# A change to a kernel

A Trainium2 kernel in Tile for eight cores. Each change is traced through the code before it is run; then its result is given, and at the end why.

## The inputs

From the reference program:

~~~python
kernel_name = 'mk_conv_preact_d2_conv_nhwc768_6defe4'
~~~

The reference program's inputs, by name, type and shape, before any split over the cores:

~~~text
x: bfloat16 [1, 48, 48, 768]
L0_conv_qkv_w: bfloat16 [2304, 768]
L0_conv_qkv_b: bfloat16 [2304]
L0_conv_proj_w: bfloat16 [768, 768]
L0_conv_proj_b: bfloat16 [768]
L0_conv_rel_pos_h: bfloat16 [95, 64]
L0_conv_rel_pos_w: bfloat16 [95, 64]
L0_conv_lora_q_A: bfloat16 [4, 768]
L0_conv_lora_q_B: bfloat16 [768, 4]
L0_conv_lora_k_A: bfloat16 [4, 768]
L0_conv_lora_k_B: bfloat16 [768, 4]
L0_conv_lora_v_A: bfloat16 [4, 768]
L0_conv_lora_v_B: bfloat16 [768, 4]
L1_conv_decay: bfloat16 [12, 2304, 2304]
L1_conv_Wq: bfloat16 [768, 768]
L1_conv_bq: bfloat16 [768]
L1_conv_Wk: bfloat16 [768, 768]
L1_conv_bk: bfloat16 [768]
L1_conv_Wv: bfloat16 [768, 768]
L1_conv_bv: bfloat16 [768]
L1_conv_Wo: bfloat16 [768, 768]
L1_conv_bo: bfloat16 [768]
~~~

## The kernel

This version passes the check below. Parts that the changes do not touch are left out, as marked.

~~~python
import contextlib
import ml_dtypes
import numpy as np
import concourse.bass as bass
import concourse.tile as tile
from concourse import mybir
F32 = mybir.dt.float32
BF = mybir.dt.bfloat16
F16 = mybir.dt.float16
AF = mybir.ActivationFunctionType
ALU = mybir.AluOpType
AX = mybir.AxisListType
PSUM = bass.MemoryType.PSUM
PE = mybir.EngineType.PE
GROUPS = [list(range(8))]
# ... lines 16 to 21 stand in the diff
        "L1_conv_Wq": (HG, None),
        "L1_conv_Wk": (HG, None),
        "L1_conv_Wv": (HG, None),
        "L1_conv_bq": (HG,),
        "L1_conv_bk": (HG,),
        "L1_conv_bv": (HG,),
        "L0_conv_lora_q_B": (HG, None),
        "L0_conv_lora_k_B": (HG, None),
        "L0_conv_lora_v_B": (HG, None),
    }
def _tables():
# ... lines 33 to 41 left out
    k1 = np.zeros((64, N), np.float16)
    k1[(m // 48) % 16, m] = 1.0
    selw = np.zeros((95, 48, 64), np.float32)
# ... lines 45 to 50 left out
    k1[32] = 1.0
# ... lines 52 to 55 left out
    jj = np.zeros((8, 2), np.float32)
# ... lines 57 to 60 left out
def kernel(tc, ins, outs):
    nc = tc.nc
    V, A, T, G, S = nc.vector, nc.scalar, nc.tensor, nc.gpsimd, nc.sync
    pid = S.partition_id()
    gp = G.partition_id()
    hg, jj = gp // 2, gp % 2
    sj = pid % 2
    tabs = {k: nc.inline_tensor(v, name="tab_" + k) for k, v in _tables().items()}
    x_in = ins["x"].rearrange("o h w c -> (o h w) c")
    out = outs[0].rearrange("o h w c -> (o h w) c")
    UN = [(0, u * 384) for u in range(6)] + [(1, u * 384) for u in range(3)]
    es = contextlib.ExitStack()
    es2 = contextlib.ExitStack()
    with es:
        C = es.enter_context(tc.tile_pool(name="cst", bufs=1))
        DR = es.enter_context(tc.tile_pool(name="dram", bufs=1, space=bass.MemoryType.DRAM))
        D0 = es.enter_context(tc.tile_pool(name="dec0", bufs=1))
        psa = es.enter_context(tc.tile_pool(name="psa", bufs=3, space=PSUM))
        psb = es.enter_context(tc.tile_pool(name="psb", bufs=2, space=PSUM))
        psv = es.enter_context(tc.tile_pool(name="psv", bufs=1, space=PSUM))
        QA = C.tile([128, 3, N], F16, name="QA")
        QB = C.tile([128, 3, H], F16, name="QB")
        KA = C.tile([128, N], F16, name="KA")
        KB = C.tile([128, N], F16, name="KB")
        VA = C.tile([128, 18, 128], F16, name="VA")
        VB = C.tile([128, 18, 128], F16, name="VB")
        pT0 = C.tile([128, 6, 768], BF, name="pT0")
        pT1 = C.tile([128, 6, 768], BF, name="pT1")
        w1raw = C.tile([128, 6, 384], BF, name="w1raw")
        send = C.tile([128, 8, 288], F16, name="send")
        rec = C.tile([128, 8, 288], F16, name="rec")
        xown = C.tile([128, 6, 288], BF, name="xown")
        gind = C.tile([128, 192], F32, name="gind")
# ... lines 94 to 108 stand in the diff
        epst = C.tile([32, 1], F32, name="epst")
        V.memset(epst[:], 1e-5)
        ejunk = C.tile([32, 1], F32, name="ejunk")
        A.activation(ejunk[:], epst[:], AF.Sqrt)
        def stats_to_scale(pool, mv, tag):
            ps = psv.tile([128, 512], F32, name="av", tag="av")
            for ct in range(6):
                T.matmul(ps[0:32, 0:2], lhsT=gind[:, ct * 32 : ct * 32 + 32], rhs=mv[:, ct, :], start=ct == 0, stop=ct == 5)
            g = pool.tile([32, 2], F32, name="g" + tag)
# ... lines 118 to 123 left out
            ps2 = psv.tile([128, 512], F32, name="av", tag="av")
            for ct in range(6):
                T.matmul(ps2[:, 2 * ct : 2 * ct + 2], lhsT=gindT[:, ct * 128 : ct * 128 + 128], rhs=g[:], start=True, stop=True)
            pv = ps2[:, 0:12].rearrange("p (t k) -> p t k", k=2)
            rstd = pool.tile([128, 6], F32, name="rstd" + tag)
            V.tensor_copy(rstd[:], pv[:, :, 1])
            rstd8 = pool.tile([128, 6], F32, name="rstd8" + tag)
            V.tensor_scalar(out=rstd8[:], in0=pv[:, :, 1], scalar1=0.125, scalar2=None, op0=ALU.mult)
            mean16 = pool.tile([128, 6], F16, name="mean16" + tag)
            V.tensor_copy(mean16[:], pv[:, :, 0])
            return rstd, rstd8, mean16
        def scale_w(w16, raw, rstd, rstd8):
            for ct in range(6):
                wr = raw(ct).rearrange("p (s f) -> p s f", s=3)
# ... lines 138 to 167 stand in the diff
                cc.remote_dma_broadcast_einops(rec[:], send[:], remote_sem=sem, rearrange="R p S f -> S p R f")
                cc.wait_inc(sem, 16, acquire=[rec[:]])
            O = pool.tile([128, 6, 288], F16, name="O" + tag)
            Ov = O[:].rearrange("p (q t) f -> p q t f", q=2)
            rv = rec[:].rearrange("p (q h j) f -> p q h j f", q=2, h=2)
            V.tensor_copy(Ov[0:64, :, 0:2, :], rv[0:64, :, 0])
            A.activation(Ov[64:128, :, 1:3, :], rv[0:64, :, 1], AF.Copy)
            V.tensor_tensor(out=Ov[0:64, :, 2, :], in0=rv[64:128, :, 1, 0, :], in1=rv[64:128, :, 1, 1, :], op=ALU.add)
            V.tensor_tensor(out=Ov[64:128, :, 0, :], in0=rv[64:128, :, 0, 0, :], in1=rv[64:128, :, 0, 1, :], op=ALU.add)
            return O
        def finish_unit(av, hd, n0, pool, copy):
            avs = pool.tile([65, 384], F32, name="avs")
            hl = pool.tile([128, 2, 3], BF, name="hl")
            rinv = pool.tile([128, 3], F32, name="rinv")
            def f1():
                copy(avs[:], av[0:65, 0:384])
            def f2():
                ps = psa.tile([128, 512], F32, name="a", tag="a")
                for t in range(3):
                    T.matmul(ps[:, t : t + 1], lhsT=avs[64:65, t * 128 : t * 128 + 128], rhs=onef[64:65, :], start=True, stop=True)
                V.reciprocal(rinv[:], ps[:, 0:3])
                V.tensor_copy(hl[:, 0, :], rinv[:])
                V.tensor_tensor(out=hl[:, 1, :], in0=rinv[:], in1=hl[:, 0, :], op=ALU.subtract)
            def f3():
                ps = psa.tile([128, 512], F32, name="a", tag="a")
                for t in range(3):
                    for e in range(2):
                        T.matmul(ps[0:64, t * 128 : t * 128 + 128], lhsT=hl[:, e, t : t + 1].broadcast_to([128, 64]), rhs=ident[:], start=e == 0, stop=e == 1)
                a = n0
                while a < n0 + 384:
                    r = a // 288
                    b = min(n0 + 384, (r + 1) * 288)
                    sl = slice(a - n0, b - n0)
                    if hd == 0:
                        V.tensor_tensor(out=send[0:64, r, a - r * 288 : b - r * 288], in0=avs[0:64, sl], in1=ps[0:64, sl], op=ALU.mult)
                    else:
                        for q in range(2):
                            V.scalar_tensor_tensor(out=send[64:128, r + 4 * q, a - r * 288 : b - r * 288], in0=avs[0:64, sl], scalar=jsel[0:64, q : q + 1], in1=ps[0:64, sl], op0=ALU.mult, op1=ALU.mult)
                    a = b
            return f1, f2, f3
        P2 = es2.enter_context(tc.tile_pool(name="p2", bufs=2))
        later = []
        def tick():
            for e in list(later):
                e[0] -= 1
                if e[0] < 0:
                    later.remove(e)
                    e[1]()
        def passA(u):
            hd, n0 = UN[u]
            Q, Kk = (QA, KA) if hd == 0 else (QB, KB)
            neg = P2.tile([128, 4], F16, name="neg", bufs=3)
            pms = {}
            def mk(t, c):
                def f():
                    if c == 0:
                        pms[t] = P2.tile([128, 6], F32, name="pm", bufs=3)
                    ps = psa.tile([128, 512], F32, name="a", tag="a")
                    T.matmul(ps[:, 0:384], lhsT=Q[:, c // 2, n0 + t * 128 : n0 + t * 128 + 128], rhs=Kk[:, c * 384 : c * 384 + 384], start=True, stop=True)
                    V.tensor_reduce(out=pms[t][:, c : c + 1], in_=ps[:, 0:384], axis=AX.X, op=ALU.max)
                    if c == 5:
                        V.tensor_reduce(out=neg[:, t : t + 1], in_=pms[t][:], axis=AX.X, op=ALU.max, negate=True)
# ... lines 230 to 237 left out
        def passB(u):
            hd, n0 = UN[u]
            Q, Kk, Vv = (QA, KA, VA) if hd == 0 else (QB, KB, VB)
            avt, Es = {}, {}
            def mkB(g):
                def f():
                    ps = psb.tile([128, 2, 512], F32, name="b", tag="b")
                    for i in range(2):
                        m = 2 * g + i
                        T.matmul(ps[:, i, 0:384], lhsT=Kk[:, m * 128 : m * 128 + 128], rhs=Q[:, m // 6, n0 : n0 + 384], start=True, stop=True)
                    E = P2.tile([128, 2, 384], F16, name="E", bufs=3)
                    A.activation(E[:], ps[:, :, 0:384], AF.Exp)
                    Es[g] = E
                return f
            def mkV(g):
                def f():
                    if g == 0:
                        avt[0] = psv.tile([128, 512], F32, name="av", tag="av")
                    av = avt[0]
                    for i in range(2):
                        m = 2 * g + i
                        T.matmul(av[:, 0:384], lhsT=Vv[:, m, :], rhs=Es[g][:, i, :], start=m == 0, stop=m == 17)
# ... lines 260 to 266 stand in the diff
        stream = []
        for u in range(9):
            steps, fin = passA(u)
            for i, s in enumerate(steps):
                stream.append((s, None))
            stream.append((None, fin))
        order = []
        pend = []
        for s, fin in stream:
# ... lines 276 to 282 left out
                pend.append([fin, 2])
        for fin, _ in pend:
            order.append([fin])
        it = iter(order)
        def take(n):
            for _ in range(n):
                for f in next(it, []):
                    f()
        with tc.tile_pool(name="p0", bufs=1) as P0:
# ... lines 292 to 297 stand in the diff
            G.dma_start(wn[64:128], wv[bass.ds(hg * 192 + 64, 64)])
            G.dma_start(ident[:], tabs["ident"][:])
            la = P0.tile([4, 3, 768], BF, name="la")
            lbn = P0.tile([128, 3, 4], BF, name="lbn")
            for s, nm in enumerate("qkv"):
                G.dma_start(la[:, s, :], ins[f"L0_conv_lora_{nm}_A"][:, :])
                lb_in = ins[f"L0_conv_lora_{nm}_B"]
                G.dma_start(lbn[0:64, s, :], lb_in[bass.ds(jj * 128, 64), :])
                G.dma_start(lbn[64:128, s, :], lb_in[64:128, :])
            G.dma_start(gind[:], tabs["gind"][:])
            G.dma_start(gindT[:], tabs["gindT"][:])
            bqkv = P0.tile([128, 3], BF, name="bqkv")
# ... lines 310 to 323 stand in the diff
            G.dma_start(rhb[:], ins["L0_conv_rel_pos_h"][bass.ds(jj * 24, 71), :])
            rev = P0.tile([95, 95], BF, name="rev")
            G.dma_start(rev[:], tabs["rev"][:])
# ... lines 327 to 341 stand in the diff
            RT = P0.tile([64, 2, 112], F16, name="RT")
            HT = P0.tile([64, 72, 96], F16, name="HT")
            V.memset(RT[:], 0.0)
            lbT = P0.tile([4, 3, 128], BF, name="lbT")
            psl = psv.tile([128, 1024], BF, name="avb", tag="av")
            for s in range(3):
                T.transpose(psl[0:4, s * 128 : s * 128 + 128], lbn[:, s, :], ident[:])
            V.tensor_scalar(out=lbT[:].rearrange("p s f -> p (s f)"), in0=psl[0:4, 0:384], scalar1=0.25, scalar2=None, op0=ALU.mult)
            wps = []
            for ct in range(6):
                if ct < 4:
                    if ct % 2 == 0:
                        pw = psb.tile([128, 2, 512], F32, name="b", tag="b")
                    ps = pw[:, ct % 2, :]
                else:
                    ps = psa.tile([128, 512], F32, name="a", tag="a")[:]
                for s in range(3):
# ... lines 359 to 369 stand in the diff
            V.tensor_copy(RT[:, 0, 0:95], ps[0:64, 0:95])
            V.tensor_copy(RT[:, 1, 0:71], ps[0:64, 96:167])
            for hd, (nr, hoff, o) in enumerate(((48, 47, 0), (24, 23, 48))):
                rt = RT[:, hd, :]
                win = bass.AP(rt.tensor, rt.offset + hoff - (nr - 1), [list(rt.ap[0]), [1, nr], [16, 3], [1, 32]])
                G.tensor_copy(HT[:, o : o + nr].rearrange("p h (v i) -> p h v i", v=3), win)
            mv = P0.tile([128, 6, 2], F32, name="mv")
            for ct in range(6):
                if ct in (1, 3):
                    A.activation(qbf[:], xT[:, ct, :], AF.Copy, accum_out=mv[:, ct, 0:1])
                    A.activation(qbf[:], xT[:, ct, :], AF.Square, accum_out=mv[:, ct, 1:2])
                    V.tensor_scalar(out=mv[:, ct, :], in0=mv[:, ct, :], scalar1=1.0 / N, scalar2=None, op0=ALU.mult)
                    continue
                st = P0.tile([128, 6, 6], F32, name="bst", tag="bst", bufs=2)
                for c in range(6):
                    V.bn_stats(out=st[:, c, :], in_=xT[:, ct, c * 384 : c * 384 + 384])
                V.bn_aggr(out=mv[:, ct, :], in_=st[:])
                m2 = P0.tile([128, 1], F32, name="m2", tag="m2", bufs=2)
                V.tensor_tensor(out=m2[:], in0=mv[:, ct, 0:1], in1=mv[:, ct, 0:1], op=ALU.mult)
# ... lines 389 to 396 stand in the diff
                for b in range(nb):
                    for ct in range(6):
                        T.matmul(ps[:, b, 0:384], lhsT=w16[:, ct, s * 128 : s * 128 + 128], rhs=xT[:, ct, c0 + b * 384 : c0 + b * 384 + 384], start=ct == 0, stop=ct == 5)
                lo, hi = ps[0:64, 0:nb, 0:384], ps[64:128, 0:nb, 0:384]
                def view(t):
                    return t[:, c0 : c0 + nb * 384].rearrange("p (b n) -> p b n", b=nb)
# ... lines 403 to 408 stand in the diff
            def rel_w(hd, Q, nr):
                qw = Q[0:64, 0, :].rearrange("p (h w) -> p w h", w=48)
                qo = Q[64:128, 0, :].rearrange("p (h w) -> p w h", w=48)
                per = 480 // nr
                for w0 in range(0, 48, per):
                    nw = min(per, 48 - w0)
                    ps = psa.tile([128, 512], F32, name="a", tag="a")
                    for i in range(nw):
                        T.matmul(ps[64:128, i * nr : (i + 1) * nr], lhsT=DT[:, w0 + i, :], rhs=qw[:, w0 + i, :], start=True, stop=True)
                    V.tensor_copy(qo[:, w0 : w0 + nw, :], ps[64:128, 0 : nw * nr].rearrange("p (w h) -> p w h", h=nr))
                V.tensor_copy(Q[64:128, 1, :], Q[64:128, 0, :])
                V.tensor_copy(Q[64:128, 2, :], Q[64:128, 0, :])
            def rel_h(hd, Q, nr):
                for h0 in range(0, nr, 10):
                    nh = min(10, nr - h0)
                    ps = psa.tile([128, 512], F32, name="a", tag="a")
                    for i in range(nh):
                        h = h0 + i
                        T.matmul(ps[0:96, i * 48 : i * 48 + 48], lhsT=HT[:, 48 * hd + nr - 1 - h, :], rhs=Q[0:64, 0, h * 48 : h * 48 + 48], start=True, stop=True)
                    A.activation(Hs[:, h0 * 48 : (h0 + nh) * 48], ps[0:96, 0 : nh * 48], AF.Copy)
# ... lines 429 to 436 stand in the diff
                    G.dma_start(QB[0:64, v, :], qbf[64:128, bass.ds(jj * H, H)])
                qk_chunk(1, 0, 2)
                rel_w(0, QA, 48)
                qk_chunk(1, 768, 2)
# ... lines 441 to 456 stand in the diff
                m = (2 * g + i) * 128
# ... lines 458 to 479 stand in the diff
            S.dma_start_transpose(pT0[:, kt, :], ins["L0_conv_proj_w"][:, kt * 128 : kt * 128 + 128])
        for kt in range(6):
            S.dma_start_transpose(pT1[:, kt, :], ins["L1_conv_Wo"][:, kt * 128 : kt * 128 + 128])
        for kt in range(6):
# ... lines 484 to 490 stand in the diff
                    d = ST.tile([128, 2, H], BF, name="stg")
                    for i in range(2):
                        m = (2 * g + i) * 128
                        rows = src[q0 : q0 + H, m : m + 128] if q0 is not None else src[bass.ds(sj * H, H), m : m + 128]
                        S.dma_start_transpose(d[:, i, :], rows)
# ... lines 496 to 508 stand in the diff
                            prev()
                        tick()
                        prev = Vs[g]
# ... lines 512 to 522 stand in the diff
            a0 = (u % 3) * 384
            avt, Es, Ps = {}, {}, {}
            def mkB(g):
                def f():
                    ps = psb.tile([128, 2, 512], F32, name="b", tag="b")
                    for i in range(2):
# ... lines 529 to 537 stand in the diff
            def mkV(g):
                def f():
                    if g == 0:
                        avt[0] = psv.tile([128, 512], F32, name="av", tag="av")
                    av = avt[0]
                    for i in range(2):
                        m = 2 * g + i
                        T.matmul(av[0:64, 0:384], lhsT=Vv[:, m, 0:64], rhs=Ps[g][:, i, :], start=m == 0, stop=m == 17)
                        T.matmul(av[64:128, 0:384], lhsT=Vv[:, m, 64:128], rhs=Es[g][:, i, :], start=m == 0, stop=m == 17)
# ... lines 547 to 553 stand in the diff
            x1T = X1.tile([128, 6, 8, 288], F16, name="x1T")
            w1T = X1.tile([128, 6, 384], F16, name="w1T")
            O = exchange_heads(X1, "0")
            st = X1.tile([128, 2, 2, 6], F32, name="st1")
            for h in range(2):
                for o2 in range(3):
                    ps = psb.tile([128, 2, 512], F32, name="b", tag="b")
                    for e in range(2):
# ... lines 562 to 565 left out
                        sq = X1.tile([128, 144], F32, name="sq", tag="sq", bufs=2)
                        A.activation(sq[:], x1own[:, ot, h * 144 : h * 144 + 144], AF.Square, accum_out=st[:, h, 1, ot : ot + 1])
            stall = X1.tile([128, 8, 24], F32, name="stall")
            with tc.collective(replica_groups=GROUPS, shared_outs=[x1T[:], stall[:]], sems=3) as cc:
                s0, s1, s2 = cc.sems
                cc.remote_dma_broadcast_einops(x1T[:, :, :, 0:144], x1own[:, :, 0:144], remote_sem=s0, repeat="R p a f -> S p a R f")
                cc.remote_dma_broadcast_einops(stall[:], st[:].rearrange("p h a b -> p (h a b)"), remote_sem=s1, repeat="R p f -> S p R f")
                cc.remote_dma_broadcast_einops(x1T[:, :, :, 144:288], x1own[:, :, 144:288], remote_sem=s2, repeat="R p a f -> S p a R f")
# ... lines 574 to 587 stand in the diff
                def rv(t, r0, nb):
# ... lines 589 to 594 stand in the diff
                        for ct in range(6):
# ... lines 596 to 601 stand in the diff
                        V.tensor_scalar(out=rv(qbf[64:128, :], r0, nb), in0=hi, scalar1=bqk[64:128, 0:1], scalar2=None, op0=ALU.add)
                    else:
# ... lines 604 to 622 stand in the diff
                        T.transpose(ps[0:96, ct * 128 : ct * 128 + 128], x1own[:, ct, tt * 96 : tt * 96 + 96], ident16[:])
                    V.tensor_copy(x1nat[:, tt, :], ps[0:96, 0:768])
        with tc.tile_pool(name="dec1", bufs=1) as D1:
# ... lines 626 to 652 stand in the diff
            yall = [P5.tile([96, 8, 768], BF, name="yall%d" % tt) for tt in range(3)]
            for tt in range(3):
                ps = psb.tile([128, 2, 512], F32, name="b", tag="b")
                for c in range(2):
                    for kt in range(6):
                        T.matmul(ps[0:96, c, 0:384], lhsT=O[:, kt, tt * 96 : tt * 96 + 96], rhs=pT1[:, kt, c * 384 : c * 384 + 384], start=kt == 0, stop=False)
                    T.matmul(ps[0:96, c, 0:384], lhsT=ones_b[:], rhs=bo_row[:, c * 384 : c * 384 + 384], start=False, stop=True)
                V.tensor_tensor(out=y[:, tt, :].rearrange("p (c f) -> p c f", c=2), in0=ps[0:96, :, 0:384], in1=x1nat[:, tt, :].rearrange("p (c f) -> p c f", c=2), op=ALU.add)
            with tc.collective(replica_groups=GROUPS, shared_outs=[t[:] for t in yall], sems=3) as cc:
                for tt in range(3):
                    cc.remote_dma_broadcast_einops(yall[tt][:], y[:, tt, :], remote_sem=cc.sems[tt], repeat="R p f -> S p R f")
# ... lines 664 to 668 left out
~~~

## The check

Each version is built for the chip and then run in the instruction-level simulator with its race detector on. The run must end, and the outputs must be finite and agree with the reference within bounds. A version can fail by a data race, a semaphore race, a deadlock, NaN or inf, wrong values, a read of memory that it has not written, or a refusal by the build. The simulator fills memory that was never written with NaN and refuses most reads of bytes that still belong to an earlier tile. Tile gives a tile its slot at its first write; tiles of one tag take their slots in the order in which the code first writes them, while other ready work may be reordered; a deadlock over slots is found when the kernel is built.

## Change 1, to the kernel above

~~~diff
--- before.py
+++ after.py
@@ -16,6 +16,7 @@
 N = 2304
 H = 1152
 HG = ("core_a", "core_b")
+LIMIT = 3600.0
 def input_shard_spec():
     return {
         "L1_conv_decay": (HG, None, None),
@@ -94,15 +95,21 @@
         gindT = C.tile([32, 768], F32, name="gindT")
         ident = C.tile([128, 128], BF, name="ident")
         ident16 = C.tile([128, 128], F16, name="ident16")
+        identf = C.tile([128, 128], F32, name="identf")
         jsel = C.tile([128, 2], F32, name="jsel")
-        ones_row = C.tile([1, 128], F16, name="ones_row")
+        ones_row = C.tile([1, 128], BF, name="ones_row")
+        ones_rf = C.tile([1, 128], F32, name="ones_rf")
+        V.memset(ones_rf[:], 1.0)
+        bones = C.tile([128, 32], BF, name="bones")
+        V.memset(bones[:], 0.0)
+        V.memset(bones[0:64, 0:16], 1.0)
+        V.memset(bones[64:128, 16:32], 1.0)
         ones_b = C.tile([1, 96], BF, name="ones_b")
         pb0 = C.tile([128, 6], F32, name="pb0")
         pb0b = C.tile([128, 6], BF, name="pb0b")
         bo_row = C.tile([1, 768], BF, name="bo_row")
-        b1 = C.tile([128, 2], BF, name="b1")
-        bv1 = C.tile([1, 128], BF, name="bv1")
-        bk81 = C.tile([128, 1], F32, name="bk81")
+        b1 = C.tile([128, 3], BF, name="b1")
+        bias1 = C.tile([128, 3], F32, name="bias1")
         tw = C.tile([1, 32], F16, name="tw")
         onef = C.tile([128, 1], F32, name="onef")
         V.memset(onef[:], 1.0)
@@ -138,30 +145,24 @@
                 wo = w16[:, ct, :].rearrange("p (s f) -> p s f", s=3)
                 A.activation(wo[:, 0::2], wr[:, 0::2], AF.Copy, scale=rstd[:, ct : ct + 1])
                 V.tensor_scalar(out=wo[:, 1], in0=wr[:, 1], scalar1=rstd8[:, ct : ct + 1], scalar2=None, op0=ALU.mult)
-        def biases(pool, w16, mean16, bq, bk8, bv, tag):
+        def biases(pool, w16, mean16, bias3, tag):
             ps = psv.tile([128, 512], F32, name="av", tag="av")
-            for s in range(2):
+            for s in range(3):
                 for ct in range(6):
                     T.matmul(ps[:, s : s + 1], lhsT=w16[:, ct, s * 128 : s * 128 + 128], rhs=mean16[:, ct : ct + 1], start=ct == 0, stop=ct == 5)
-            bqk = pool.tile([128, 2], F32, name="bqk" + tag)
-            V.tensor_tensor(out=bqk[:, 0:1], in0=bq, in1=ps[:, 0:1], op=ALU.subtract)
-            V.tensor_tensor(out=bqk[:, 1:2], in0=bk8, in1=ps[:, 1:2], op=ALU.subtract)
-            ps = psv.tile([128, 512], F32, name="av", tag="av")
-            for ct in range(6):
-                T.matmul(ps[0:1, 0:128], lhsT=mean16[:, ct : ct + 1], rhs=w16[:, ct, 256:384], start=ct == 0, stop=ct == 5)
-            bvr = pool.tile([1, 128], F16, name="bvr" + tag)
-            V.tensor_tensor(out=bvr[:], in0=bv, in1=ps[0:1, 0:128], op=ALU.subtract)
-            return bqk, bvr
-        def v_tiles(w16, xT, bvr, t0, nt):
+            bq = pool.tile([128, 3], F32, name="bq" + tag)
+            V.tensor_tensor(out=bq[:], in0=bias3, in1=ps[:, 0:3], op=ALU.subtract)
+            return bq
+        def v_turn(vT, t0, nt):
+            ps = psa.tile([128, 8, 128], F16, name="a16", tag="a")
+            for i in range(nt):
+                T.transpose(ps[:, i, :], vT[:, (t0 + i) * 128 : (t0 + i) * 128 + 128], ident16[:])
+            A.activation(VA[:, t0 : t0 + nt, 0:64], ps[:, 0:nt, 0:64], AF.Copy)
+            V.tensor_copy(VB[:, t0 : t0 + nt, 0:64], ps[:, 0:nt, 64:128])
+        def warm(n):
             ps = psa.tile([128, 512], F32, name="a", tag="a")
-            for i in range(nt):
-                tk = (t0 + i) * 128
-                for ct in range(6):
-                    T.matmul(ps[:, i * 128 : i * 128 + 128], lhsT=xT[:, ct, tk : tk + 128], rhs=w16[:, ct, 256:384], start=ct == 0, stop=False)
-                T.matmul(ps[:, i * 128 : i * 128 + 128], lhsT=ones_row[:], rhs=bvr[:], start=False, stop=True)
-            pv = ps[:, 0 : nt * 128].rearrange("p (t o) -> p t o", o=128)
-            A.activation(VA[:, t0 : t0 + nt, 0:64], pv[:, :, 0:64], AF.Copy)
-            V.tensor_copy(VB[:, t0 : t0 + nt, 0:64], pv[:, :, 64:128])
+            for _ in range(n):
+                T.matmul(ps[:], lhsT=KA[:, 0:128], rhs=KA[:, 128:640], start=True, stop=True)
         def exchange_heads(pool, tag):
             with tc.collective(replica_groups=GROUPS, shared_outs=[rec[:]], sems=1) as cc:
                 (sem,) = cc.sems
@@ -260,7 +261,7 @@
                     if g == 8:
                         fs = finish_unit(av, hd, n0, P2, lambda o, i: A.activation(o, i, AF.Copy))
                         fs[0]()
-                        later.extend([[2, fs[1]], [4, fs[2]]])
+                        later.extend([[4, fs[1]], [7, fs[2]]])
                 return f
             return [mkB(g) for g in range(9)], [mkV(g) for g in range(9)]
         fins = {}
@@ -292,6 +293,10 @@
             xT = P0.tile([128, 6, N], BF, name="xT")
             for ct in range(6):
                 S.dma_start_transpose(xT[:, ct, :], x_in[:, ct * 128 : ct * 128 + 128])
+            selw = P0.tile([95, 3072], BF, name="selw", tag="sh")
+            S.dma_start(selw[:], tabs["selw"][:])
+            S.dma_start(KA[64:128, :], tabs["k1"][:])
+            S.dma_start(KB[64:128, :], tabs["k1"][:])
             wn = P0.tile([128, 3, 768], BF, name="wn")
             wv = ins["L0_conv_qkv_w"].rearrange("(s r) c -> r s c", s=3)
             G.dma_start(wn[0:64], wv[bass.ds(hg * 192 + jj * 128, 64)])
@@ -310,14 +315,8 @@
             bv_ = ins["L0_conv_qkv_b"].rearrange("(s r) -> r s", s=3)
             G.dma_start(bqkv[0:64], bv_[bass.ds(hg * 192 + jj * 128, 64)])
             G.dma_start(bqkv[64:128], bv_[bass.ds(hg * 192 + 64, 64)])
-            bvrow = P0.tile([1, 128], BF, name="bvrow")
-            bflat = ins["L0_conv_qkv_b"].rearrange("(o f) -> o f", o=1)
-            G.dma_start(bvrow[:, 0:64], bflat[:, bass.ds(1536 + hg * 192 + jj * 128, 64)])
-            G.dma_start(bvrow[:, 64:128], bflat[:, bass.ds(1536 + hg * 192 + 64, 64)])
             rwn = P0.tile([95, 64], BF, name="rwn")
             G.dma_start(rwn[:], ins["L0_conv_rel_pos_w"][:, :])
-            selw = P0.tile([95, 3072], BF, name="selw", tag="sh")
-            G.dma_start(selw[:], tabs["selw"][:])
             rhn = P0.tile([95, 64], BF, name="rhn")
             G.dma_start(rhn[:], ins["L0_conv_rel_pos_h"][:, :])
             rhb = P0.tile([71, 64], BF, name="rhb")
@@ -327,15 +326,15 @@
             rev71 = P0.tile([71, 71], BF, name="rev71")
             G.dma_start(rev71[:], tabs["rev71"][:])
             G.dma_start(jsel[:], tabs["jsel"][bass.ds(gp, 1), :].broadcast_to([128, 2]))
-            G.dma_start(KA[64:128, :], tabs["k1"][:])
-            G.dma_start(KB[64:128, :], tabs["k1"][:])
             V.tensor_copy(ident16[:], ident[:])
+            G.tensor_copy(identf[:], ident[:])
             V.memset(VA[:, :, 64:128], 1.0)
             V.memset(VB[:, :, 64:128], 1.0)
             V.memset(ones_row[:], 1.0)
             V.memset(ones_b[:], 1.0)
-            bk8 = P0.tile([128, 1], F32, name="bk8")
-            V.tensor_scalar(out=bk8[:], in0=bqkv[:, 1:2], scalar1=0.125, scalar2=None, op0=ALU.mult)
+            bias0 = P0.tile([128, 3], F32, name="bias0")
+            V.tensor_copy(bias0[:], bqkv[:])
+            V.tensor_scalar(out=bias0[:, 1:2], in0=bqkv[:, 1:2], scalar1=0.125, scalar2=None, op0=ALU.mult)
             w16 = P0.tile([128, 6, 384], F16, name="w16")
             qbf = P0.tile([128, N], F16, name="qbf")
             DT = P0.tile([64, 48, 64], F16, name="DT")
@@ -359,11 +358,6 @@
                     T.matmul(ps[:, s * 128 : s * 128 + 128], lhsT=wn[:, s, ct * 128 : ct * 128 + 128], rhs=ident[:], start=True, stop=False)
                     T.matmul(ps[:, s * 128 : s * 128 + 128], lhsT=la[:, s, ct * 128 : ct * 128 + 128], rhs=lbT[:, s, :], start=False, stop=True)
                 wps.append(ps)
-            DTf = DT[:].rearrange("p w c -> p (w c)")
-            for i in range(6):
-                ps = psv.tile([128, 512], F32, name="av", tag="av")
-                T.matmul(ps[0:64, :], lhsT=rwn[:], rhs=selw[:, i * 512 : i * 512 + 512], start=True, stop=True)
-                A.activation(DTf[:, i * 512 : i * 512 + 512], ps[0:64, :], AF.Copy)
             ps = psv.tile([128, 512], F32, name="av", tag="av")
             T.matmul(ps[0:64, 0:95], lhsT=rhn[:], rhs=rev[:], start=True, stop=True)
             T.matmul(ps[0:64, 96:167], lhsT=rhb[:], rhs=rev71[:], start=True, stop=True)
@@ -389,8 +383,18 @@
                 V.tensor_tensor(out=mv[:, ct, 1:2], in0=mv[:, ct, 1:2], in1=m2[:], op=ALU.add)
             rstd, rstd8, mean16 = stats_to_scale(P0, mv, "0")
             scale_w(w16, lambda ct: wps[ct][:, 0:384], rstd, rstd8)
-            bqk, bvr = biases(P0, w16, mean16, bqkv[:, 0:1], bk8[:], bvrow[:], "0")
-            A.activation(ejunk[:], epst[:], AF.Exp)
+            bqk = biases(P0, w16, mean16, bias0[:], "0")
+            A.activation(ejunk[:], bqk[0:32, 0:1], AF.Exp, scale=0.0)
+            DTf = DT[:].rearrange("p w c -> p (w c)")
+            def dt_build():
+                for i in range(6):
+                    ps = psa.tile([128, 512], F32, name="a", tag="a")
+                    T.matmul(ps[0:64, :], lhsT=rwn[:], rhs=selw[:, i * 512 : i * 512 + 512], start=True, stop=True)
+                    if i % 2:
+                        A.activation(DTf[:, i * 512 : i * 512 + 512], ps[0:64, :], AF.Copy)
+                    else:
+                        V.tensor_copy(DTf[:, i * 512 : i * 512 + 512], ps[0:64, :])
+            vT = P0.tile([128, N], F16, name="vT")
             Hs = P0.tile([96, N], F16, name="Hs", tag="sh")
             def qk_chunk(s, c0, nb):
                 ps = psb.tile([128, 2, 512], F32, name="b", tag="b")
@@ -403,6 +407,8 @@
                 if s == 0:
                     A.activation(view(QA[0:64, 0, :]), lo, AF.Identity, bias=bqk[0:64, 0:1], scale=1.0)
                     V.tensor_scalar(out=view(qbf[64:128, :]), in0=hi, scalar1=bqk[64:128, 0:1], scalar2=None, op0=ALU.add)
+                elif s == 2:
+                    A.activation(view(vT), ps[:, 0:nb, 0:384], AF.Identity, bias=bqk[:, 2:3], scale=1.0)
                 else:
                     A.activation(view(KA[0:64, :]), lo, AF.Identity, bias=bqk[0:64, 1:2], scale=1.0)
                     V.tensor_scalar(out=view(KB[0:64, :]), in0=hi, scalar1=bqk[64:128, 1:2], scalar2=None, op0=ALU.add)
@@ -429,8 +435,10 @@
                 for v in range(3):
                     V.tensor_copy(Q[64:80, v, :], Hs[32 * v : 32 * v + 16, 0 : nr * 48])
             with tc.manual_schedule(engines={PE}):
-                for c in range(3):
-                    qk_chunk(0, c * 768, 2)
+                qk_chunk(0, 0, 2)
+                dt_build()
+                qk_chunk(0, 768, 2)
+                qk_chunk(0, 1536, 2)
                 for v in range(3):
                     if v:
                         G.dma_start(QA[0:64, v, :], QA[0:64, 0, :])
@@ -441,16 +449,23 @@
                 rel_h(0, QA, 48)
                 qk_chunk(1, 1536, 2)
                 rel_w(1, QB, 24)
-                v_tiles(w16, xT, bvr, 0, 4)
+                qk_chunk(2, 0, 2)
                 rel_h(1, QB, 24)
-                for i, t0 in enumerate(range(4, 18, 2)):
-                    v_tiles(w16, xT, bvr, t0, 2)
-                    take(3)
-                take(3)
+                take(4)
+                qk_chunk(2, 768, 2)
+                take(6)
+                v_turn(vT, 0, 6)
+                take(4)
+                qk_chunk(2, 1536, 2)
+                take(6)
+                v_turn(vT, 6, 6)
+                take(4)
+                v_turn(vT, 12, 6)
             S.dma_start(xown[:], xT[:, :, bass.ds(pid * 288, 288)])
         dA = ins["L1_conv_decay"][bass.ds(sj * 2, 1)].rearrange("o n m -> (o n) m")
         dB = ins["L1_conv_decay"][1]
         d0 = []
+        scr = {}
         for g in range(9):
             d = D0.tile([128, 2, H], BF, name="dA0_%d" % g, tag="d%d" % g)
             for i in range(2):
@@ -458,22 +473,23 @@
                 S.dma_start_transpose(d[:, i, :], dA[0:H, m : m + 128])
             G.tensor_copy(tw[:, g : g + 1], d[0:1, 1, 0:1])
             d0.append(d)
+            sc = DR.tile([128, 2, H], BF, name="scrA0_%d" % g)
+            G.dma_start(sc[:], d[:])
+            scr[0, g] = sc
         w1s = DR.tile([384, 768], BF, name="w1s")
         for s, nm in enumerate("qkv"):
             w_in = ins["L1_conv_W" + nm]
             G.dma_start(w1s[s * 128 : s * 128 + 64, :], w_in[bass.ds(jj * 128, 64), :])
             G.dma_start(w1s[s * 128 + 64 : s * 128 + 128, :], w_in[64:128, :])
-        for s, nm in enumerate("qk"):
+        for s, nm in enumerate("qkv"):
             b_in = ins["L1_conv_b" + nm].rearrange("(f o) -> f o", o=1)
             G.dma_start(b1[0:64, s : s + 1], b_in[bass.ds(jj * 128, 64), :])
             G.dma_start(b1[64:128, s : s + 1], b_in[64:128, :])
-        b_in = ins["L1_conv_bv"].rearrange("(o f) -> o f", o=1)
-        G.dma_start(bv1[:, 0:64], b_in[:, bass.ds(jj * 128, 64)])
-        G.dma_start(bv1[:, 64:128], b_in[:, 64:128])
         G.dma_start(pb0b[:], ins["L0_conv_proj_b"].rearrange("(t p) -> p t", p=128))
         G.tensor_copy(pb0[:], pb0b[:])
         G.dma_start(bo_row[:], ins["L1_conv_bo"].rearrange("(o f) -> o f", o=1))
-        G.tensor_scalar(out=bk81[:], in0=b1[:, 1:2], scalar1=0.125, scalar2=None, op0=ALU.mult)
+        G.tensor_copy(bias1[:], b1[:])
+        G.tensor_scalar(out=bias1[:, 1:2], in0=b1[:, 1:2], scalar1=0.125, scalar2=None, op0=ALU.mult)
         for kt in range(6):
             S.dma_start_transpose(w1raw[:, kt, :], w1s[:, kt * 128 : kt * 128 + 128])
         for kt in range(6):
@@ -484,7 +500,6 @@
             G.tensor_copy(rec[0:1, 0, 32 + kt : 33 + kt], w1raw[0:1, kt, 0:1])
             G.tensor_copy(rec[0:1, 0, 40 + kt : 41 + kt], pT0[0:1, kt, 0:1])
             G.tensor_copy(rec[0:1, 0, 48 + kt : 49 + kt], pT1[0:1, kt, 0:1])
-        scr = {}
         with tc.tile_pool(name="stg", bufs=3) as ST:
             for k, (src, q0) in enumerate(((dA, H), (dB, None))):
                 for g in range(9):
@@ -496,13 +511,16 @@
                     sc = DR.tile([128, 2, H], BF, name="scr%d_%d" % (k, g))
                     G.dma_start(sc[:], d[:])
                     G.tensor_copy(tw[:, 9 + k * 9 + g : 10 + k * 9 + g], d[0:1, 1, 0:1])
-                    scr[k, g] = sc
+                    scr[k + 1, g] = sc
             G.tensor_copy(rec[0:1, 0, 0:27], tw[:, 0:27])
             with tc.manual_schedule(engines={PE}):
                 prev = None
                 for u in range(9):
                     Bs, Vs = passB(u)
                     for g in range(9):
+                        if prev is not None and g == 0:
+                            prev()
+                            prev = None
                         Bs[g]()
                         take(2)
                         if prev is not None:
@@ -512,11 +530,14 @@
                 prev()
                 while later:
                     tick()
+                warm(14)
         es2.close()
         X0 = es.enter_context(tc.tile_pool(name="x0", bufs=1))
         P4 = es.enter_context(tc.tile_pool(name="p4", bufs=2))
         x1own = X0.tile([128, 6, 288], F16, name="x1own")
         x1nat = X0.tile([96, 3, 768], F16, name="x1nat")
+        safe = X0.tile([128, 1], F32, name="safe")
+        unsafe = X0.tile([1, 1], mybir.dt.int32, name="unsafe")
         def passB1(u, dd):
             hd, n0 = UN[u]
             Q, Kk, Vv = (QA, KA, VA) if hd == 0 else (QB, KB, VB)
@@ -529,9 +550,9 @@
                         m = (2 * g + i) * 128
                         r = 64 * i
                         T.matmul(ps[:, i, 0:384], lhsT=Kk[r : r + 64, m : m + 128], rhs=Q[r : r + 64, 0, n0 : n0 + 384], start=True, stop=True, tile_position=(r, 0))
-                    E = P4.tile([128, 2, 384], BF, name="E", bufs=9)
-                    A.activation(E[:], ps[:, :, 0:384], AF.Exp)
-                    Pt = P4.tile([128, 2, 384], BF, name="Pt", bufs=9)
+                    E = P4.tile([128, 2, 384], BF, name="E", bufs=7)
+                    A.activation(E[:], ps[:, :, 0:384], AF.Exp, scale=safe[:, 0:1])
+                    Pt = P4.tile([128, 2, 384], BF, name="Pt", bufs=7)
                     V.tensor_tensor(out=Pt[:], in0=E[:], in1=dd[g][:, :, a0 : a0 + 384], op=ALU.mult)
                     Es[g], Ps[g] = E, Pt
                 return f
@@ -547,7 +568,7 @@
                     if g == 8:
                         fs = finish_unit(av, hd, n0, P4, V.tensor_copy)
                         fs[0]()
-                        later.extend([[2, fs[1]], [4, fs[2]]])
+                        later.extend([[4, fs[1]], [7, fs[2]]])
                 return f
             return [mkB(g) for g in range(9)], [mkV(g) for g in range(9)]
         with tc.tile_pool(name="x1", bufs=1) as X1:
@@ -574,14 +595,17 @@
                 cc.wait_inc(s0, 16, acquire=[x1T[:, :, :, 0:144]])
                 cc.wait_inc(s1, 16, acquire=[stall[:]])
                 cc.wait_inc(s2, 16, acquire=[x1T[:, :, :, 144:288]])
-            A.activation(ejunk[:], epst[:], AF.Sqrt)
+            A.activation(ejunk[:], st[0:32, 1, 1, 5:6], AF.Sqrt, scale=0.0)
+            warm(18)
             mv1 = X1.tile([128, 6, 2], F32, name="mv1")
             V.tensor_reduce(out=mv1[:].rearrange("p c s -> p s c"), in_=stall[:].rearrange("p r (h s c) -> p s c r h", h=2, s=2), axis=AX.XY, op=ALU.add)
             V.tensor_scalar(out=mv1[:], in0=mv1[:], scalar1=1.0 / N, scalar2=None, op0=ALU.mult)
             rstd, rstd8, mean16 = stats_to_scale(X1, mv1, "1")
             scale_w(w1T, lambda ct: w1raw[:, ct, :], rstd, rstd8)
-            bqk, bvr = biases(X1, w1T, mean16, b1[:, 0:1], bk81[:], bv1[:], "1")
-            A.activation(ejunk[:], epst[:], AF.Exp)
+            bqk = biases(X1, w1T, mean16, bias1[:], "1")
+            A.activation(ejunk[:], bqk[0:32, 0:1], AF.Exp, scale=0.0)
+            vT = X1.tile([128, N], F16, name="vT1")
+            mx = X1.tile([128, 2, 2], F32, name="mx")
             x1f = x1T[:].rearrange("p a r f -> p a (r f)")
             qbf = X1.tile([128, N], F16, name="qbf1")
             def qk1(s, h):
@@ -589,6 +613,7 @@
                     nr = 3 if nb == 2 else 2
                     v = t.rearrange("p (r h i) -> p r h i", h=2, i=144)[:, r0 : r0 + nb * nr, h, :]
                     return v.rearrange("p (b r) i -> p b r i", b=nb)
+                sq2 = X1.tile([128, H], BF, name="sq2", tag="sq2", bufs=2) if s < 2 else None
                 for r0, nr, nb in ((0, 3, 2), (6, 2, 1)):
                     ps = psb.tile([128, 2, 512], F32, name="b", tag="b")
                     for b in range(nb):
@@ -596,6 +621,10 @@
                             T.matmul(ps[:, b, 0 : nr * 144], lhsT=w1T[:, ct, s * 128 : s * 128 + 128], rhs=x1T[:, ct, r0 + b * nr : r0 + b * nr + nr, h * 144 : h * 144 + 144], start=ct == 0, stop=ct == 5)
                     pv = ps[:, 0:nb, 0 : nr * 144].rearrange("p b (r i) -> p b r i", i=144)
                     lo, hi = pv[0:64], pv[64:128]
+                    if s == 2:
+                        A.activation(rv(vT, r0, nb), pv, AF.Identity, bias=bqk[:, 2:3], scale=1.0)
+                        continue
+                    A.activation(sq2[:, r0 * 144 : (r0 + nb * nr) * 144].rearrange("p (b r i) -> p b r i", b=nb, i=144), pv, AF.Square, bias=bqk[:, s : s + 1], scale=1.0)
                     if s == 0:
                         A.activation(rv(QA[0:64, 0, :], r0, nb), lo, AF.Identity, bias=bqk[0:64, 0:1], scale=1.0)
                         A.activation(rv(QA[64:128, 0, :], r0, nb), lo, AF.Identity, bias=bqk[0:64, 0:1], scale=1.0)
@@ -604,19 +633,54 @@
                         A.activation(rv(KA[0:64, :], r0, nb), lo, AF.Identity, bias=bqk[0:64, 1:2], scale=1.0)
                         V.tensor_scalar(out=rv(KA[64:128, :], r0, nb), in0=lo, scalar1=bqk[0:64, 1:2], scalar2=None, op0=ALU.add)
                         V.tensor_scalar(out=rv(KB[64:128, :], r0, nb), in0=hi, scalar1=bqk[64:128, 1:2], scalar2=None, op0=ALU.add)
+                def norms():
+                    ps = psa.tile([128, 512], F32, name="a", tag="a")
+                    for c in range(4):
+                        T.matmul(ps[32 * c : 32 * c + 32, 0:288], lhsT=bones[:], rhs=sq2[:, c * 288 : c * 288 + 288], start=True, stop=True, tile_position=(0, 32 * c))
+                    V.tensor_reduce(out=mx[:, s, h : h + 1], in_=ps[:, 0:288], axis=AX.X, op=ALU.max)
+                return norms if s < 2 else None
+            def safety():
+                m2 = X1.tile([128, 2], F32, name="mx2")
+                V.tensor_tensor(out=m2[:], in0=mx[:, :, 0], in1=mx[:, :, 1], op=ALU.max)
+                ps = psa.tile([128, 512], F32, name="a", tag="a")
+                for s in range(2):
+                    T.transpose(ps[0:1, s * 128 : s * 128 + 128], m2[:, s : s + 1], identf[:])
+                m4 = X1.tile([1, 2, 2], F32, name="mx4")
+                V.tensor_reduce(out=m4[:], in_=ps[0:1, 0:256].rearrange("p (s c d r) -> p s d c r", s=2, c=4, d=2), axis=AX.XY, op=ALU.max)
+                pr = X1.tile([1, 2], F32, name="mxp")
+                V.tensor_tensor(out=pr[:], in0=m4[:, 0, :], in1=m4[:, 1, :], op=ALU.mult)
+                sf = X1.tile([1, 2], F32, name="sf")
+                V.tensor_scalar(out=pr[:], in0=pr[:], scalar1=LIMIT, scalar2=None, op0=ALU.is_le)
+                V.tensor_tensor(out=sf[:, 0:1], in0=pr[:, 0:1], in1=pr[:, 1:2], op=ALU.mult)
+                ps = psa.tile([128, 512], F32, name="a", tag="a")
+                T.matmul(ps[:, 0:1], lhsT=ones_rf[:], rhs=sf[:, 0:1], start=True, stop=True)
+                V.tensor_copy(safe[:], ps[:, 0:1])
+                V.tensor_scalar(out=unsafe[:], in0=sf[:, 0:1], scalar1=-1.0, scalar2=1.0, op0=ALU.mult, op1=ALU.add)
             with tc.manual_schedule(engines={PE}):
+                nq = None
                 for h in range(2):
-                    qk1(0, h)
-                    qk1(1, h)
+                    for s in range(3):
+                        nx = qk1(s, h)
+                        if nq:
+                            nq()
+                        nq = nx
+                        if s == 2:
+                            nq = None
+                    if h == 1:
+                        safety()
                 G.dma_start(QB[0:64, 0, :], qbf[64:128, bass.ds(jj * H, H)])
                 G.dma_start(QB[64:128, 0, :], qbf[64:128, bass.ds(jj * H, H)])
                 S.dma_start(KB[0:64, :], KB[64:128, :])
                 avq = []
                 Bs, Vs = passB1(0, d0)
                 for g in range(9):
-                    v_tiles(w1T, x1f, bvr, 2 * g, 2)
                     Bs[g]()
+                    if g % 2 == 0 and g < 6:
+                        v_turn(vT, 3 * g, 6)
                     avq.append(Vs[g])
+                    if g % 2 and g > 2:
+                        avq.pop(0)()
+                        avq.pop(0)()
                 for tt in range(3):
                     ps = psa.tile([128, 1024], F16, name="a16", tag="a")
                     for ct in range(6):
@@ -626,27 +690,69 @@
             dd = [d0, [], []]
             for g in range(9):
                 d = D1.tile([128, 2, H], BF, name="dA1_%d" % g)
-                S.dma_start(d[:], scr[0, g][:])
+                S.dma_start(d[:], scr[1, g][:])
                 dd[1].append(d)
             with tc.manual_schedule(engines={PE}):
                 for u in range(1, 9):
                     if u == 3:
                         for g in range(9):
                             d = D0.tile([128, 2, H], BF, name="dB_%d" % g, tag="d%d" % g)
-                            S.dma_start(d[:], scr[1, g][:])
+                            S.dma_start(d[:], scr[2, g][:])
                             dd[2].append(d)
                     Bs, Vs = passB1(u, dd[u // 3])
                     for g in range(9):
                         Bs[g]()
                         avq.append(Vs[g])
-                        avq.pop(0)()
-                        if len(avq) > 3 and g % 2:
-                            avq.pop(0)()
-                        tick()
+                        if (u * 9 + g) % 2:
+                            n = 3 if len(avq) > 4 else 2
+                            for _ in range(n):
+                                avq.pop(0)()
+                                tick()
                 for f in avq:
                     f()
+                    tick()
                 while later:
                     tick()
+                warm(14)
+        flag = nc.values_load(unsafe[0:1, 0:1], min_val=0, max_val=1)
+        with tc.If(flag > 0):
+            with tc.tile_pool(name="slow", bufs=2) as SL:
+                for u in range(9):
+                    hd, n0 = UN[u]
+                    Q, Kk, Vv = (QA, KA, VA) if hd == 0 else (QB, KB, VB)
+                    a0 = (u % 3) * 384
+                    neg = SL.tile([128, 4], BF, name="sneg")
+                    for t in range(3):
+                        pm = SL.tile([128, 6], F32, name="spm")
+                        for c in range(6):
+                            ps = psa.tile([128, 512], F32, name="a", tag="a")
+                            T.matmul(ps[:, 0:384], lhsT=Q[0:64, 0, n0 + t * 128 : n0 + t * 128 + 128], rhs=Kk[0:64, c * 384 : c * 384 + 384], start=True, stop=True)
+                            V.tensor_reduce(out=pm[:, c : c + 1], in_=ps[:, 0:384], axis=AX.X, op=ALU.max)
+                        V.tensor_reduce(out=neg[:, t : t + 1], in_=pm[:], axis=AX.X, op=ALU.max, negate=True)
+                    ps = psa.tile([128, 512], F32, name="a", tag="a")
+                    for t in range(3):
+                        T.matmul(ps[0:1, t * 128 : t * 128 + 128], lhsT=neg[:, t : t + 1], rhs=ident[:], start=True, stop=True)
+                    nrow = SL.tile([1, 384], BF, name="nrow")
+                    V.tensor_copy(nrow[:], ps[0:1, 0:384])
+                    av = psv.tile([128, 512], F32, name="av", tag="av")
+                    for g in range(9):
+                        ps = psb.tile([128, 2, 512], F32, name="b", tag="b")
+                        for i in range(2):
+                            m = (2 * g + i) * 128
+                            T.matmul(ps[:, i, 0:384], lhsT=Kk[0:64, m : m + 128], rhs=Q[0:64, 0, n0 : n0 + 384], start=True, stop=False)
+                            T.matmul(ps[:, i, 0:384], lhsT=ones_row[:], rhs=nrow[:], start=False, stop=True)
+                        E = SL.tile([128, 2, 384], BF, name="sE")
+                        A.activation(E[:], ps[:, :, 0:384], AF.Exp)
+                        dt_ = SL.tile([128, 2, 384], BF, name="sd")
+                        S.dma_start(dt_[:], scr[u // 3, g][:, :, a0 : a0 + 384])
+                        Pt = SL.tile([128, 2, 384], BF, name="sP")
+                        V.tensor_tensor(out=Pt[:], in0=E[:], in1=dt_[:], op=ALU.mult)
+                        for i in range(2):
+                            m = 2 * g + i
+                            T.matmul(av[0:64, 0:384], lhsT=Vv[:, m, 0:64], rhs=Pt[:, i, :], start=m == 0, stop=m == 17)
+                            T.matmul(av[64:128, 0:384], lhsT=Vv[:, m, 64:128], rhs=E[:, i, :], start=m == 0, stop=m == 17)
+                    for f in finish_unit(av, hd, n0, SL, V.tensor_copy):
+                        f()
         with tc.tile_pool(name="p5", bufs=1) as P5:
             O = exchange_heads(P5, "1")
             y = P5.tile([96, 3, 768], BF, name="y")
~~~

### Trace

1. Hunks in order.
- `LIMIT`, new constants `identf`, `ones_rf`, `bones`; `ones_row` becomes bf16; `b1` grows to three columns; `bias1` replaces `bv1` and `bk81`.
- `biases` now gives three columns from one `av` bank; `v_turn` and `warm` replace `v_tiles`, both on tag "a".
- The `later` delays become 4 and 7 (twice).
- `selw` and the `k1` loads move to the S queue; `bvrow` goes; `bias0` replaces `bk8`.
- The `DT` build moves into `dt_build` on tag "a"; `vT` is new; `qk_chunk` gets s == 2; the PE order is rewritten.
- `scrA0_*` DRAM copies are added and the `scr` keys shift by one.
- Last V of a unit is issued before the next unit's first B; `warm(14)`.
- `safe` and `unsafe`; E and Pt go from 9 to 7 slots; exp gets `scale=safe`.
- `qk1` gets s == 2, `sq2`, `norms`, `safety`; the loops that drain `avq` change.
- `values_load`, `tc.If` and a slow path are added.

2. Space in phase p0. Constants, padded to 32 bytes: QA 13824, QB 6912, KA and KB 9216, VA and VB 9216, pT0 and pT1 18432, w1raw 4608, send and rec 9216, xown 3456, gind and gindT 3840, identities 1024, jsel 32, ones and bones 1024, bo_row 1536, seven small tiles 224, tw 64. The sum is 82624. D0 holds 9 × 4608 = 41472. P2 has E 4608, avs 3072 and about 320 of small tiles, so 8000. P0 has xT 27648, wn and la 9216, tag "sh" 6144, w16 and qbf 9216, DT 6144, HT 13824, vT 4608, RT and lbT 1216, the rest about 1440: 79456. The total is 211552, under about 208 KiB by about 1,200. The lines left out in `stats_to_scale` and `passA` could add small tiles. The printed lines fit.

3. Space in phase x1: 82624 + 41472 + X0 8128 + P4 (7 × 1536 × 2 + 3200 = 24704) + X1 (x1T 27648, w1T, vT and qbf 13824, O 3456, sq2 4608, sq 1152, stall 768, small about 550, so 52006). The total is about 208934, with some 4 KB spare. Cutting E and Pt to 7 pays for the new tiles.

4. Do `selw` and `Hs` collide in tag "sh", bufs=1? `selw` is first written by the S DMA, and is last read in `dt_build`. `Hs` is first written in `rel_h(0, QA, 48)`. PE order puts `dt_build` second and `rel_h` later, so the slot frees without a cycle. `rel_w` also reads DT only after `dt_build`.

5. PSUM at `dt_build`: `wps` holds two psb tiles and two psa tiles until `scale_w`, which is traced before it. The six tiles rotate through three slots, each drained by ACT or DVE. No wait points back.

6. `biases`: the groups for s = 0, 1, 2 run to the end in turn in one bank. Each start clears only the bits, as the Trainium skill's PSUM page states, and finished columns keep their data. The k column uses weights scaled by 1/8 and `bias0[:, 1:2]` scaled by 0.125, so signs and scales match.

7. `v_turn`: [128, 8, 128] F16 is 2048 bytes, one bank. Transposes are F16 into F16 with even 128-element runs, which the page's pairing rule needs. Trips in layer 0: `v_turn(vT, 0, 6)` reads tokens 0 to 767, written by `qk_chunk(2, 0, 2)`; the next reads 768 to 1535, the last 1536 to 2303. All follow their chunks. Channels 0 to 63 go to VA, 64 to 127 to VB; the ones columns 64 to 127 are not touched.

8. Are passA steps lost? Before: 3 × 7 + 3 = 24. Now 4 + 6 + 4 + 6 + 4 = 24. The same progress holds when passB begins.

9. passB order: at g = 0, `prev()` issues V8 of the last unit, then B0. Entries [4, f2] and [7, f3] fire at the ticks of g = 4 and g = 7, before the next V8, and avs has two slots. At the end `while later` drains. No slot cycle.

10. Layer 1 slots. u = 0: pops of two at g = 3, 5, 7 leave V6, V7, V8. u = 1, g = 0: index 9 is odd, four entries, two popped; g = 1: three; g = 2: four, then two. The middle keeps this rhythm, and u = 8, g = 8 has index 80, so three are left and drained. At most four E are pending against 7 slots. Ticks follow pops, so f3 fires at the eighth tick after V8 and the next V8 comes after the ninth.

11. `norms`: does `sq2` survive? bufs=2: qk1(0,h) and qk1(1,h) fill two slots; norms of s = 0 is called after qk1(1,h), norms of s = 1 after qk1(2,h), before the next h takes a slot. Columns 0 to 863 and 864 to 1151 are both written before reading; 4 × 288 = 1152. Outputs lie on partitions 32c, one column tile each, which the skill allows in one bank.

12. `safety`: all four `mx` columns are written. Row 32c + 16d + r matches "(s c d r)". Transposes are F32 with `identf`, written by GpSimd from SBUF. `safe` is written before any passB1 exp in program order, and [128, 1] is a legal scale pointer. A norm product of at most 3600 bounds a score by 60, and exp(60), about 1e26, is finite in bf16 and fp32. If unsafe, exp(0) = 1 and the slow path rewrites `send`.

13. `rv(vT, r0, nb)` calls `t.rearrange` on a tile, where other calls pass a slice. The notation for tensors has `rearrange` on the tensor itself, and no printed line refuses it. This stays a small doubt.

14. `scr` keys: units 0 to 2 use `scr[0, g]`, dA1 loads `scr[1, g]`, dB loads `scr[2, g]`; the writers use `scr[0, g]` and `scr[k + 1, g]`. They agree. dB's slots wait on DVE reads of unit 2, all issued earlier.

15. `warm` reads KA columns 0 to 639. These are written in both layers, and the later overwrite by `qk1` is a tracked dependency. Its output is never read. The new ACT table warmers read `bqk` and `st[:, 1, 1, 5]`, both written; scale 0 keeps them finite.

16. Slow path: `ones_row` and `nrow` are both bf16, so the accumulating row is legal; a rounded maximum cancels in the softmax. Its pool opens after D1 closes, so space is ample. `unsafe` is int32 and written in `safety`. The Trainium skill does not say how the value load behaves in the build.

17. Weighing: no race, slot cycle, unwritten read or value fault came out. The riskiest new access is the exp's `scale=safe[:, 0:1]`, closed by `V.tensor_copy(safe[:], ps[:, 0:1])` ahead of passB1. What remains is build risk: the branch, the tile `rearrange` and about 1,200 spare bytes in phase p0. The forecast is a pass.

Verdict before the run: it passes the check (chance of passing: 73 in 100).

### Result

The version passed the check.

## Why change 1 passed

A near version was refused by the build:

~~~text
ValueError: Not enough space for pool "x1" with 50.75 kb per partition, max_allocated=0 in MemoryType.SB. There was 48.59375 kb per partition left
Pool allocated at kernel.py:639
~~~

From that version to this one:

~~~diff
--- before.py
+++ after.py
@@ -551,7 +551,7 @@
                         r = 64 * i
                         T.matmul(ps[:, i, 0:384], lhsT=Kk[r : r + 64, m : m + 128], rhs=Q[r : r + 64, 0, n0 : n0 + 384], start=True, stop=True, tile_position=(r, 0))
-                    E = P4.tile([128, 2, 384], BF, name="E", bufs=9)
+                    E = P4.tile([128, 2, 384], BF, name="E", bufs=7)
                     A.activation(E[:], ps[:, :, 0:384], AF.Exp, scale=safe[:, 0:1])
-                    Pt = P4.tile([128, 2, 384], BF, name="Pt", bufs=9)
+                    Pt = P4.tile([128, 2, 384], BF, name="Pt", bufs=7)
                     V.tensor_tensor(out=Pt[:], in0=E[:], in1=dd[g][:, :, a0 : a0 + 384], op=ALU.mult)
                     Es[g], Ps[g] = E, Pt
@@ -679,4 +679,7 @@
                         v_turn(vT, 3 * g, 6)
                     avq.append(Vs[g])
+                    if g % 2 and g > 2:
+                        avq.pop(0)()
+                        avq.pop(0)()
                 for tt in range(3):
                     ps = psa.tile([128, 1024], F16, name="a16", tag="a")
~~~

The point on which the near version failed is the room for pool "x1". Its tiles include the added `vT1` (4608 bytes) and `sq2` in two slots (4608 bytes). The near version's message asks for 50.75 KiB where 48.59375 KiB were left, 2.15625 KiB too little. That is a capacity rule, from the message.

`bufs=7` on both `E` and `Pt` keeps it right. Two slots fewer on each of two tags, at 1536 bytes a slot, frees 6144 bytes. That leaves 54.59375 KiB for the same 50.75 KiB, so 3.84375 KiB stay spare.

Seven slots alone would probably not suffice. Unit 0 issues nine B steps. Without `avq.pop(0)()` in that loop, the eighth E waits for V step 0, which PE issues only after the next unit's first B. That B needs a "b" bank which the waiting exp must free, so a slot deadlock is likely (not run).

`if g % 2 and g > 2:` issues two V steps at g = 3, 5 and 7, so at most four pairs are pending. Each V step follows its `v_turn`: calls at g = 0, 2, 4 fill tiles 0–5, 6–11, 12–17, and the pops read tiles 0–3, 4–7, 8–11. In later units `(u * 9 + g) % 2` keeps the count at four or less.

On a chip. No chip run of this version is shown, and a pass in the simulator leaves that open.

The trace in hindsight. Step 3 with step 10 decided it: the space in x1, and the pending count against seven slots. Step 3's "about" figures recount well: the message gives 51968 bytes for the pool against 52006, and, with the 6144 bytes freed, it leaves 3936 bytes spare against "some 4 KB".

The pass settles the doubt of step 13 (`rearrange` on a tile), the build of the branch in step 16, and that phase p0 of step 2, with its estimated remainder and lines left out, fits. Whether the slow arm was executed is not shown. Step 3 did not ask what seven slots would do without the added pops, though step 10 counts them.

To carry over. When new tiles are paid for by cutting slots of tiles that a deferred queue holds, add up the pool in bytes and count the most entries pending at once against the new slot number, the first unit included.
